# A change to a kernel

A Trainium2 kernel in raw Bass. Each change is traced through the code before it is run; then its result is given, and at the end why.

## The inputs

From the reference program:

~~~python
kernel_name = 'mk_seq_preln_d1_jaxref_r8_ae5e54'
~~~

The reference program's inputs, by name, type and shape:

~~~text
L0_attn_x: float32 [4, 512, 128]
L0_attn_Wd_q_w: float32 [128, 64]
L0_attn_Wd_q_b: float32 [64]
L0_attn_Wu_q_w: float32 [64, 128]
L0_attn_Wu_q_b: float32 [128]
L0_attn_Wq_r_w: float32 [64, 128]
L0_attn_Wq_r_b: float32 [128]
L0_attn_Wk_r_w: float32 [128, 128]
L0_attn_Wk_r_b: float32 [128]
L0_attn_Wd_kv_w: float32 [128, 64]
L0_attn_Wd_kv_b: float32 [64]
L0_attn_Wu_k_w: float32 [64, 128]
L0_attn_Wu_k_b: float32 [128]
L0_attn_Wu_v_w: float32 [64, 128]
L0_attn_Wu_v_b: float32 [128]
L0_attn_Wo_w: float32 [128, 128]
L0_attn_Wo_b: float32 [128]
L0_ffn_Wr: float32 [128, 64]
L0_ffn_br: float32 [64]
L0_ffn_Wup: float32 [64, 128, 32]
L0_ffn_bup: float32 [64, 32]
L0_ffn_Wgate: float32 [64, 128, 32]
L0_ffn_bgate: float32 [64, 32]
L0_ffn_Wdown: float32 [64, 32, 128]
L0_ffn_bdown: float32 [64, 128]
~~~

## The kernel

This version passes the check below. Parts that the changes do not touch are left out, as marked.

~~~python
from contextlib import ExitStack
import concourse.bass as bass
from concourse import mybir
F32 = mybir.dt.float32
BF16 = mybir.dt.bfloat16
I32 = mybir.dt.int32
ALU = mybir.AluOpType
ACT = mybir.ActivationFunctionType
AX = mybir.AxisListType.X
P = 128
B, S, D = 4, 512, 128
NT = S // P
H, HD = 16, 8
LAT = 64
E, HE = 64, 32
GRP, TOPK = 64, 16
TOK = B * S
BUDGET = TOK // GRP * TOPK
HALF = TOK // 2
NB = HALF // GRP
RUN = S // 2
NE = E * HE // P
EPT = P // HE
SCALE = 1.0 / float(H + LAT + LAT) ** 0.5
EPS = 1e-5
QROWS = 48
MROWS = 2
KST = QROWS + MROWS
NPRE, NPOST = 9, 7
NQ = 4
UQ = 2 * NT
NQUAD = B * NQ
ST_LAG = 28
PV_LAG = 5
PT = 8
SORT = [(m, d) for m in (2 ** k for k in range(1, 11)) for d in [0] + [m >> j for j in range(2, 11) if m >> j]]
STAGES_RUN = sum(m <= 256 for m, _ in SORT)
STAGES_PAIR = sum(m <= 512 for m, _ in SORT)
SLOTS = 16 * NQUAD + ST_LAG + 2 * PV_LAG + 2
EARLY = 3 * NE
EARLY_FIRST, EARLY_DIGIT, EARLY_COUNT = 30, 1, 2
DIRECT = 5
DIGITS = 8
WD, WKR, WKRS, WR, WO = 0, 128, 256, 384, 448
WUQ, WQR, WQRS = 0, 128, 256
WUK, WUV = 0, 128
CBD, CCQ, CAQ, CBQ, CCK, CAK, CBK, CUP, CGT = 0, 1, 2, 3, 4, 5, 6, 7, 23
KID, KCOS, KSIN = 0, 128, 640
KTRI, KBLK, KH01, KPAIR, KOTHER, KNEXT, KONE = 0, 128, 256, 384, 512, 640, 768
KEND = 896
def pre_base(b):
    return b * NPRE + max(b - 2, 0) * NPOST
def post_base(b):
    return min(b + 3, B) * NPRE + b * NPOST
def pre_slot(b, k):
    return 64 * (b - 1) + 8 + 3 * k if b else k - NPRE
POST_AT = [34, 37, 40, 43, 51, 54, 61]
def post_slot(b, k):
    return 64 * (b + 1) + POST_AT[k]
def nat_use(n):
    return n + max(0, (n + 12) // 16 - 1)
def mt_use(g):
    return min(16 * (g + 1) + 4, 16 * NQUAD) + g
def build(nc, x, wa, wb, cols, rows, wup, wgate, wdown, bdown, trig, cst, selc, kdig, out):
    ctx = ExitStack()
    with ctx:
        def sb(name, shape, dt=F32):
            return ctx.enter_context(nc.sbuf_tensor(name, shape, dt))
        def sem(name):
            return ctx.enter_context(nc.semaphore(name))
        parts_dram = nc.dram_tensor("parts_dram", (B, 2, 2, 3 * 8, 8 * S), BF16, kind="Internal").ap()
# ... lines 72 to 84 left out
        ident = trig_s[:, KID:KID + P]
        identb = sb("identb", [P, P], BF16)
        cosT, sinT = trig_s[:, KCOS:KCOS + S], trig_s[:, KSIN:KSIN + S]
        xin = sb("xin", [P, B, NT, P])
# ... lines 89 to 99 left out
        qst = sb("qst", [P, 2, 8, S], BF16)
        kst = sb("kst", [P, 2, 8, S], BF16)
        vaug = sb("vaug", [P, 2, NT, H, 32])
        mx = sb("mx", [P, 2, NT, 4])
# ... lines 104 to 117 left out
        other = pt_f[:, 0:HALF]
        kst_f = kst[:, :, :, :].rearrange("p a h t -> p (a h t)")
        fsp = kst_f[:, 0:3 * HALF].rearrange("p (c t) -> p c t", c=3)
        msf = kst_f[0:E, 3 * HALF:3 * HALF + 2 * TOK].bitcast(F32)
# ... lines 122 to 132 left out
        one = sb("one", [P, 16])
# ... lines 134 to 141 left out
        def tiles(flat, first, count):
            return [flat[:, S * k:S * k + S] for k in range(first, first + count)]
# ... lines 144 to 153 left out
        bank = [ctx.enter_context(nc.psum_tensor(f"bank{i}", [P, 512], F32)) for i in range(2)]
        stp = ctx.enter_context(nc.psum_tensor("stp", [P, 2, 2, S], F32))
        obank = ctx.enter_context(nc.psum_tensor("obank", [P, S], F32))
        misc = ctx.enter_context(nc.psum_tensor("misc", [P, 512], F32))
# ... lines 158 to 162 left out
        misc_filled = sem("misc_filled")
        misc_free = sem("misc_free")
        xn_ready = sem("xn_ready")
        var_ready = sem("var_ready")
# ... lines 167 to 205 left out
        def pre_bank(b, k):
            if b:
                return misc[:, :]
            return (misc[:, :], bank[0][:, :], bank[1][:, :], stp[:, 0, 0], stp[:, 0, 1], stp[:, 1, 0],
                    stp[:, 1, 1], obank[:, :], misc[:, :])[k]
        block = ctx.enter_context(nc.Block())
        def h2(q, g1):
            return 4 * (q // 2) + 2 * g1 + q % 2
        @block.sync
        def _(sp):
# ... lines 216 to 225 left out
            def stack(b):
                for a in range(2):
# ... lines 228 to 232 left out
                    if b < 2:
                        sp.wait_ge(vzero, 1)
                    if b >= 2 and a == 0:
                        sp.wait_ge(st_filled, 32 * (b - 1))
                    for hp in range(2):
                        for r0, reps in ((0, 3), (24, 2), (40, 1)):
# ... lines 239 to 243 left out
                            else:
                                part = 3 - reps
                                src = parts_dram[b, 1, hp, 8 * part:8 * part + 8]
                                sp.dma_start(kst[r:r + 8 * reps, b % 2],
                                             src.unsqueeze(0).broadcast_to([reps, 8, 8 * S]))\
                                  .then_inc(stacks_ready[b % 2], 16)
            def mrows(g):
                b, q = divmod(g, NQ)
                sp.wait_ge(nat_free, mt_use(g) + 1)
                for p in range(MROWS):
                    for hp in range(2):
                        a = h2(q, 0)
                        r, m = 64 * hp + QROWS + p, 4 * p + 2 * hp
                        sp.dma_start(qst[r:r + 1, b % 2, a:a + 3:2, :], mts[m:m + 2, g % 2, :])\
                          .then_inc(mrows_ready[g % 2], 16)
            stack(0)
            for b in range(B):
                for q in range(NQ):
                    if q == 2 and b + 1 < B:
                        stack(b + 1)
                    mrows(NQ * b + q)
# ... lines 265 to 287 left out
        def _(pool):
            steps = [0]
            def link(ins):
                steps[0] += 1
                ins.then_inc(pool_step, 1)
                pool.wait_ge(pool_step, steps[0])
            def rsqrt(k):
                pool.wait_ge(var_ready, k + 1)
                pool.tensor_tensor(rstd[:, :], vare[:, :], half_neg[:, :], ALU.pow).then_inc(rstd_ready, 1)
            link(pool.memset(half_neg[:, :], -0.5))
            rsqrt(0)
            pool.wait_ge(loaded_w, 96)
            pool.tensor_copy(identb[:, :], ident).then_inc(consts_ready, 1)
            pool.memset(vaug[:, :, :, :, :], 0.0).then_inc(pool_step, 1)
            steps[0] += 1
            pool.memset(kst[:, :, :, :], 1.0).then_inc(vzero, 1)
            pool.wait_ge(pool_step, steps[0])
            v = vaug[:, :, :, :, :].rearrange("p a k (f j) c -> p (a k f) j c", j=2)
            for j in range(2):
                pool.memset(v[:, :, j, 16 * j + 8:16 * j + 9], 1.0).then_inc(vzero, 1)
            def split(b):
                for a in range(2):
                    pool.wait_ge(misc_free, pre_base(b) + 5 + 3 * a)
                    link(pool.tensor_tensor(rope[:, a, 2], rope[:, a, 2], rope[:, a, 1], ALU.add))
                    pool.wait_ge(parts_stored[b - 1], 64)
                    link(pool.tensor_copy(parts[:, a, 0], rope[:, a, 2]))
                    link(pool.tensor_tensor(rope[:, a, 1], rope[:, a, 2], parts[:, a, 0], ALU.subtract))
                    link(pool.tensor_copy(parts[:, a, 1], rope[:, a, 1]))
                    pool.tensor_tensor(parts[:, a, 2], rope[:, a, 1], parts[:, a, 1], ALU.subtract)\
                        .then_inc(parts_ready, 1)
            def residual(b):
                pool.wait_ge(loaded_x[b], 16)
                if b:
                    pool.wait_ge(misc_free, post_base(b - 1) + 4)
                pool.tensor_tensor(xbo[:, :, :], xin[:, b],
                                   rows_s[:, 128:256].unsqueeze(1).broadcast_to([P, NT, P]), ALU.add)\
                    .then_inc(xbo_ready, 1)
            k = 1
# ... lines 326 to 339 left out
            pool.tensor_copy(sel_s[:, :], selc_s[0:96, :]).then_inc(consts_ready, 1)
            pool.wait_ge(pv_done, NT * NQUAD)
            pool.wait_ge(parts_stored[B - 1], 64)
            pool.wait_ge(misc_free, post_base(B - 1) + NPOST)
            for t in range(EARLY):
                pool.wait_ge(silu_done, t + 1)
                pool.wait_ge(gate_out, t + 1)
                pool.tensor_tensor(early_u[t], act_s[:, t % 2], u_s[:, t % 2], ALU.mult).then_inc(early_done, 1)
        @block.scalar
        def _(act):
            def pre_task(b, k):
                base = pre_base(b) + k + 1
                if k == 0:
                    act.wait_ge(misc_filled, base)
                    if b:
                        act.wait_ge(misc_free, base - 1)
                    nc.scalar.activation(xnT[:, :].rearrange("d (p i) -> d i p", i=NT),
                                         pre_bank(b, k).rearrange("d (i p) -> d i p", i=NT), ACT.Copy)\
                        .then_inc(misc_free, 1)
                if k == 1:
                    act.wait_ge(misc_filled, base)
                    nc.scalar.activation(ctT[:, :], pre_bank(b, k), ACT.Identity, bias=cols_s[:, CBD:CBD + 1])\
                        .then_inc(misc_free, 1)
            def post_task(b, k):
                base = post_base(b) + k + 1
                if k == 2:
                    act.wait_ge(misc_filled, base)
                    nc.scalar.activation(otT[:, :, :], misc[:, :], ACT.Copy).then_inc(misc_free, 1)
                if k == 4:
                    act.wait_ge(misc_filled, base)
                    nc.scalar.activation(x2T[:, S * b:S * b + S].rearrange("d (p i) -> d i p", i=NT),
                                         misc[:, :].rearrange("d (i p) -> d i p", i=NT), ACT.Copy)\
                        .then_inc(misc_free, 1)
                if k == 6:
                    act.wait_ge(misc_filled, base)
                    nc.scalar.activation(scT[:, RUN * b:RUN * b + RUN], misc[:, 0:RUN], ACT.Copy)\
                        .then_inc(misc_free, 1)
            def router_exp(b):
                act.wait_ge(logits_ready, b + 1)
                nc.scalar.activation(sc[:, :, :], sc[:, :, :], ACT.Exp).then_inc(rexp_ready, 1)
            def ffn_out(blk):
                act.wait_ge(down_done, NE * (blk + 1))
                if blk:
                    act.wait_ge(yt_filled, blk)
                nc.scalar.activation(yT, obank[:, :], ACT.Copy).then_inc(yT_ready, 1)
            for dst, src in ((trig_s[:, 0:KCOS], trig[:, 0:KCOS]), (wa_s[:, :], wa), (cols_s[:, :], cols), (wb_s[:, :], wb)):
                act.dma_start(dst, src).then_inc(loaded_w, 16)
            act.wait_ge(loaded_w, 96)
            for k in range(2):
                pre_task(0, k)
            for n in range(SLOTS + 64):
                u = (n - ST_LAG) // 2
                if (n - ST_LAG) % 2 == 0 and 0 <= u < UQ * NQUAD:
                    act.wait_ge(st_filled, u + 1)
                    if u >= PT:
                        act.wait_ge(pv_done, (u - PT) // 2 + 1)
                    nc.scalar.activation(pt[:, u % PT], stp[:, u % 2], ACT.Exp, scale=SCALE)\
                        .then_inc(exp_done, 1)
                if (n - ST_LAG) % 2 == 0 and u % UQ == 2 and (u // UQ) % 2 == 0 and 0 < u // UQ <= NQUAD:
                    g = u // UQ - 1
                    s = (g % NQ) // 2
                    act.wait_ge(pv_done, NT * (g + 1))
                    if g >= NQ:
                        act.wait_ge(misc_filled, post_base(g // NQ - 1) + s + 1)
                    nc.scalar.activation(osb[:, s], obank[:, :], ACT.Copy).then_inc(o_out, 1)
                for b in range(1, B):
                    for k in range(2):
                        if n == pre_slot(b, k):
                            pre_task(b, k)
                for b in range(B):
                    for k in (2, 4, 6):
                        if n == post_slot(b, k):
                            post_task(b, k)
                    if n == post_slot(b, 5) + 2:
                        router_exp(b)
            act.wait_ge(loaded_ffn, 112)
            act.wait_ge(pv_done, NT * NQUAD)
            for t in range(B * NE):
                n = t % NE
                act.wait_ge(up_filled, t + 1)
                if t >= 2:
                    act.wait_ge(early_done, min(t - 1, EARLY))
                if t >= EARLY + 2:
                    act.wait_ge(u_done, t - 1 - EARLY)
                nc.scalar.activation(act_s[:, t % 2], bank[t % 2][:, :], ACT.Silu,
                                     bias=cols_s[:, CUP + n:CUP + n + 1]).then_inc(silu_done, 1)
                if t < EARLY:
                    act.wait_ge(gate_filled, t + 1)
                    nc.scalar.activation(u_s[:, t % 2], stp[:, 0, t % 2], ACT.Identity,
                                         bias=cols_s[:, CGT + n:CGT + n + 1]).then_inc(gate_out, 1)
                if t == EARLY - 1:
                    for blk in range(EARLY // NE - 1):
                        ffn_out(blk)
                if t % NE == 1 and t > EARLY:
                    ffn_out(t // NE - 1)
            ffn_out(B - 1)
        @block.tensor
        def _(pe):
            def tile_w(c):
                return wa_s[:, c:c + P]
            def pre_task(b, k):
                base = pre_base(b) + k
                if b:
                    pe.wait_ge(misc_free, base)
                elif k:
                    pe.wait_ge(misc_free, min(k, 2))
                if k == 0:
                    pe.wait_ge(xn_ready, b + 1)
                    for i in range(NT):
                        last = nc.tensor.transpose(pre_bank(b, k)[:, P * i:P * i + P], xn[:, i], ident)
                elif k == 1:
                    last = nc.tensor.matmul(pre_bank(b, k), tile_w(WD), xnT[:, :], start=True, stop=True)
                elif k in (2, 3, 4):
                    c = (WQR, WQRS, WUQ)[k - 2]
                    last = nc.tensor.matmul(pre_bank(b, k), wb_s[0:64, c:c + P], ctT[0:64, :], start=True, stop=True)
                elif k in (5, 6):
                    last = nc.tensor.matmul(pre_bank(b, k), tile_w((WKR, WKRS)[k - 5]), xnT[:, :], start=True, stop=True)
                elif k == 7:
                    last = nc.tensor.matmul(pre_bank(b, k), wb_s[64:128, WUK:WUK + P], ctT[64:128, :],
                                            start=True, stop=True)
                else:
                    for i in range(NT):
                        last = nc.tensor.matmul(pre_bank(b, k)[:, P * i:P * i + P], ctT[64:128, P * i:P * i + P],
                                                wb_s[64:128, WUV:WUV + P], start=True, stop=True)
                last.then_inc(misc_filled, 1)
            def post_task(b, k):
                pe.wait_ge(misc_free, post_base(b) + k)
                if k in (0, 1):
                    pe.wait_ge(o_out, 2 * b + k + 1)
                    for i in range(NT):
                        last = nc.tensor.transpose(misc[:, P * i:P * i + P], osb[:, k, i::NT], ident)
                elif k == 2:
                    for i in range(NT):
                        last = nc.tensor.transpose(misc[:, P * i:P * i + P], ot[:, i], ident)
                elif k == 3:
                    for i in range(NT):
                        last = nc.tensor.matmul(misc[:, P * i:P * i + P], otT[:, i], tile_w(WO), start=True, stop=True)
                elif k == 4:
                    pe.wait_ge(xn2_ready, b + 1)
                    for i in range(NT):
                        last = nc.tensor.transpose(misc[:, P * i:P * i + P], xn[:, i], ident)
                elif k == 5:
                    for i in range(NT):
                        c = S * b + P * i
                        last = nc.tensor.matmul(misc[:, E * i:E * i + E], x2T[:, c:c + P], wa_s[:, WR:WR + E],
                                                start=True, stop=True)
                else:
                    pe.wait_ge(sc_ready, b + 1)
                    for i in range(NT):
                        r, c = 64 * (i // 2), P * (i % 2)
                        last = nc.tensor.matmul(misc[r:r + 64, c:c + P], sc[:, i], ident, start=True, stop=True)
                last.then_inc(misc_filled, 1)
            def nat(n):
                g, i = divmod(n, 16)
                b, q = divmod(g, NQ)
                t, g1, hp = i // 4, i // 2 % 2, i % 2
                if i == 0 and q == 0:
                    pe.wait_ge(stacks_ready[b % 2], 16 * 12 * (b // 2 + 1))
                use = nat_use(n)
                if use >= 2:
                    pe.wait_ge(nat_free, use - 1)
                r, h = 64 * hp, h2(q, g1)
                nc.tensor.matmul(bank[use % 2][:, :], qst[r:r + QROWS, b % 2, h, P * t:P * t + P],
                                 kst[r:r + QROWS, b % 2, h, :], start=True, stop=True).then_inc(nat_filled, 1)
            def max_rows(g):
                use = mt_use(g)
                pe.wait_ge(nat_free, use - 1)
                pe.wait_ge(mparts_ready, g + 1)
                o = bank[use % 2][0:4 * MROWS, 0:S // 2].bitcast(BF16)
                for t in range(NT):
                    last = nc.tensor.transpose(o[:, P * t:P * t + P],
                                               mpart[:, g % 2, t].rearrange("p a b -> p (a b)"), identb[:, :])
                last.then_inc(nat_filled, 1)
            def scores(u):
                g, k = divmod(u, UQ)
                b, q = divmod(g, NQ)
                kt, g1 = divmod(k, 2)
                if k == 0:
                    pe.wait_ge(mrows_ready[g % 2], 16 * 2 * MROWS * (g // 2 + 1))
                if u >= 2:
                    pe.wait_ge(exp_done, u - 1)
                h = h2(q, g1)
                for hp in range(2):
                    r = 64 * hp
                    last = nc.tensor.matmul(stp[:, u % 2, hp], kst[r:r + KST, b % 2, h, P * kt:P * kt + P],
                                            qst[r:r + KST, b % 2, h, :], start=True, stop=True)
                last.then_inc(st_filled, 1)
            def weigh(v):
                g, kt = divmod(v, NT)
                b, q = divmod(g, NQ)
                j = q % 2
                pe.wait_ge(exp_done, 2 * v + 2)
                if kt == 0:
                    pe.wait_ge(misc_free, pre_base(b) + NPRE)
                if kt == 0 and j == 0 and g:
                    pe.wait_ge(o_out, g // 2)
                for hp in range(2):
                    for g1 in range(2):
                        c = 32 * (2 * hp + g1)
                        last = nc.tensor.matmul(obank[c:c + 32, :], vaug[:, b % 2, kt, 8 * hp + h2(q, g1)],
                                                pt[:, (2 * v + g1) % PT, hp], start=(j == 0 and kt == 0),
                                                stop=(j == 1 and kt == NT - 1), tile_position=(0, c))
                last.then_inc(pv_done, 1)
            pe.wait_ge(loaded_w, 96)
            for k in range(NPRE):
                pre_task(0, k)
            pe.wait_ge(consts_ready, 1)
            pe.wait_ge(vzero, 3)
            for n in range(SLOTS + 64):
                if n < 16 * NQUAD:
                    nat(n)
                if n >= 16 and n % 16 == 3 and n // 16 <= NQUAD:
                    max_rows(n // 16 - 1)
                if (n - ST_LAG) % 2 == 0 and n >= ST_LAG:
                    u = (n - ST_LAG) // 2
                    if u < UQ * NQUAD:
                        scores(u)
                    if u >= PV_LAG and (u - PV_LAG) % 2 == 0 and u - PV_LAG < UQ * NQUAD:
                        weigh((u - PV_LAG) // 2)
                for b in range(1, B):
                    for k in range(NPRE):
                        if n == pre_slot(b, k):
                            pre_task(b, k)
                for b in range(B):
                    for k in range(NPOST):
                        if n == post_slot(b, k):
                            post_task(b, k)
            pe.wait_ge(loaded_ffn, 112)
            def up_gate(t):
                blk, n = divmod(t, NE)
                xb = x2T[:, S * blk:S * blk + S]
                if t >= 2:
                    pe.wait_ge(silu_done, t - 1)
                nc.tensor.matmul(bank[t % 2][:, :], wup_s[:, P * n:P * n + P], xb, start=True, stop=True)\
                    .then_inc(up_filled, 1)
                if t >= 2:
                    pe.wait_ge(gate_out, min(t - 1, EARLY))
                if t >= EARLY + 2:
                    pe.wait_ge(u_done, t - 1 - EARLY)
                nc.tensor.matmul(stp[:, 0, t % 2], wgate_s[:, P * n:P * n + P], xb, start=True, stop=True)\
                    .then_inc(gate_filled, 1)
            for t in range(EARLY_FIRST):
                up_gate(t)
            def summed(k, jobs):
                pe.wait_ge(rmat_in, k + 1)
                for c, w, mat, rhs in jobs:
                    last = nc.tensor.matmul(misc[:, c:c + w], cst_s[:, mat:mat + P], rhs, start=True, stop=True)
                last.then_inc(rmat_out, 1)
            for s in range(DIGITS):
                summed(s, [(0, 16, KONE, cnt[:, :])])
                for k in range(EARLY_DIGIT):
                    up_gate(EARLY_FIRST + s * EARLY_DIGIT + k)
            done = EARLY_FIRST + DIGITS * EARLY_DIGIT
            summed(DIGITS, [(0, 1, KONE, one[:, 0:1]), (1, NB, KTRI, eq[:, :]), (17, NB, KBLK, eq[:, :]),
                            (33, 1, KH01, one[:, 1:2])])
            pe.wait_ge(rmat_in, DIGITS + 2)
            nc.tensor.transpose(misc[0:1, 0:P], one[:, 4:5], ident).then_inc(rmat_out, 1)
            pe.wait_ge(rmat_in, DIGITS + 3)
            nc.tensor.transpose(misc[:, P:P + 1], trow[0:1, P:2 * P], ident[0:1, 0:1]).then_inc(rmat_out, 1)
            for k in range(EARLY_COUNT):
                up_gate(done + k)
            summed(DIGITS + 3, [(0, 2, KPAIR, one[:, 6:8]), (2, B, KOTHER, eqc[:, :]), (2 + B, B, KNEXT, eqc[:, :])])
            for t in range(done + EARLY_COUNT, EARLY):
                up_gate(t)
            pe.wait_ge(fsp_ready, 3)
            for k in range(B * NT):
                b, i = divmod(k, NT)
                for half in range(2):
                    r = 64 * half
                    last = nc.tensor.matmul(misc[r:r + 64, k:k + 1], ping[0][:, RUN * b + i:RUN * b + RUN:NT],
                                            cst_s[:, KBLK + r:KBLK + r + 1], start=True, stop=True)
            last.then_inc(den_done, 1)
            pe.wait_ge(loaded_ffn, 112)
            pe.wait_ge(consts_ready, 2)
            pe.wait_ge(gate_out, EARLY)
            def mask(t):
                blk, n = divmod(t, NE)
                if t >= 2:
                    pe.wait_ge(h_done, t - 1)
                if t == DIRECT:
                    pe.wait_ge(fs_ready, 16 * 14)
                if t < DIRECT:
                    for half in range(2):
                        r = 64 * half
                        for part in range(3):
                            last = nc.tensor.matmul(stp[:, 1 - half, t % 2, 0:RUN], sel_s[r:r + 32, P * n:P * n + P],
                                                    fsp[r:r + 32, part, RUN * blk:RUN * blk + RUN],
                                                    start=part == 0, stop=part == 2)
                else:
                    last = nc.tensor.matmul(stp[:, 1, t % 2], sel_s[:, P * (n % 8):P * (n % 8) + P],
                                            fs[:, n // 8, S * blk:S * blk + S], start=True, stop=True)
                last.then_inc(mask_filled, 1)
            def down(t):
                blk, n = divmod(t, NE)
                pe.wait_ge(h_done, t + 1)
                if n == 0 and blk:
                    pe.wait_ge(yT_ready, blk)
                if n == NE - 1:
                    nc.tensor.matmul(obank[:, :], bdown_s[:, :], msf[:, S * blk:S * blk + S], start=False, stop=False)
                nc.tensor.matmul(obank[:, :], wdown_s[:, n], h_s[:, t % 3], start=n == 0, stop=n == NE - 1)\
                    .then_inc(down_done, 1)
            def back(blk):
                pe.wait_ge(yT_ready, blk + 1)
                pe.wait_ge(y_ready, blk + 0) if blk else pe.wait_ge(den_done, 1)
                for i in range(NT):
                    last = nc.tensor.transpose(misc[:, P * i:P * i + P], vaug_f[:, 7, i::NT], ident)
                last.then_inc(yt_filled, 1)
            for t in range(B * NE):
                blk, n = divmod(t, NE)
                if t >= EARLY:
                    up_gate(t)
                mask(t)
                if t >= 2:
                    down(t - 2)
                if n == 5 and blk:
                    back(blk - 1)
            down(B * NE - 2)
            down(B * NE - 1)
            back(B - 1)
        @block.vector
        def _(dve):
            steps = [0]
            V = nc.vector
            def link(ins):
                steps[0] += 1
                ins.then_inc(dve_step, 1)
                dve.wait_ge(dve_step, steps[0])
            def norm_stats(src):
                for i in range(NT):
                    last = V.bn_stats(stats[:, i], src[:, i])
                link(last)
                for i in range(NT):
                    last = V.bn_aggr(mv[:, i], stats[:, i])
                link(last)
                V.tensor_scalar(vare[:, :], mv[:, :, 1], EPS, None, ALU.add).then_inc(var_ready, 1)
            def norm_apply(src, k):
                dve.wait_ge(rstd_ready, k + 1)
                for i in range(NT):
                    last = V.tensor_scalar(xn[:, i], src[:, i], mv[:, i, 0:1], rstd[:, i:i + 1],
                                           ALU.subtract, ALU.mult)
                return last
            first_norm, second_norm = (0, 1, 2, 4), (3, 5, 6, 7)
            def pre_stats(b):
                dve.wait_ge(loaded_x[b], 16)
                norm_stats(xin[:, b])
            def pre_norm(b):
                norm_apply(xin[:, b], first_norm[b]).then_inc(xn_ready, 1)
            def pre_task(b, k):
                dve.wait_ge(misc_filled, pre_base(b) + k + 1)
                if k in (2, 3, 5, 6):
                    a, c = divmod(k - 2, 3)
                    if b:
                        dve.wait_ge(parts_ready, 2 * (b - 1) + a + 1)
                    col = ((CAQ, CBQ), (CAK, CBK))[a][c]
                    V.scalar_tensor_tensor(out=rope[:, a, c], in0=pre_bank(b, k), scalar=cols_s[:, col:col + 1],
                                           in1=(cosT, sinT)[c], op0=ALU.add, op1=ALU.mult).then_inc(misc_free, 1)
                elif k in (4, 7):
                    a = (k - 4) // 3
                    col = (CCQ, CCK)[a]
                    dve.wait_ge(misc_free, pre_base(b) + k)
                    V.scalar_tensor_tensor(out=rope[:, a, 2], in0=pre_bank(b, k), scalar=cols_s[:, col:col + 1],
                                           in1=rope[:, a, 0], op0=ALU.add, op1=ALU.add).then_inc(misc_free, 1)
                elif k == 8:
                    dve.wait_ge(vzero, 3)
                    if b >= 2:
                        dve.wait_ge(pv_done, NT * NQ * (b - 1))
                    m = pre_bank(b, k).rearrange("p (k f j d) -> p (k f) j d", k=NT, j=2, d=HD)
                    bv = rows_s[:, 0:128].rearrange("p (f j d) -> p f j d", j=2, d=HD)
                    vv = vaug[:, b % 2].rearrange("p k (f j) c -> p k f j c", j=2)
                    mm = pre_bank(b, k).rearrange("p (k f j d) -> p k f j d", k=NT, j=2, d=HD)
                    for j in range(2):
                        last = V.tensor_tensor(vv[:, :, :, j, 16 * j:16 * j + HD], mm[:, :, :, j, :],
                                               bv[:, :, j, :].unsqueeze(1).broadcast_to([P, NT, H // 2, HD]), ALU.add)
                        if j == 0:
                            link(last)
                    last.then_inc(misc_free, 1)
            def split_first(a):
                link(V.tensor_tensor(rope[:, a, 2], rope[:, a, 2], rope[:, a, 1], ALU.add))
                link(V.tensor_copy(parts[:, a, 0], rope[:, a, 2]))
                link(V.tensor_tensor(rope[:, a, 1], rope[:, a, 2], parts[:, a, 0], ALU.subtract))
                link(V.tensor_copy(parts[:, a, 1], rope[:, a, 1]))
                V.tensor_tensor(parts[:, a, 2], rope[:, a, 1], parts[:, a, 1], ALU.subtract).then_inc(parts_ready, 1)
            def post_task(b, k):
                if k in (0, 1, 3, 5):
                    dve.wait_ge(misc_filled, post_base(b) + k + 1)
                if k in (0, 1):
                    m = misc[:, :].rearrange("p (r c) -> p r c", c=16)
                    link(V.reciprocal(rden[:, k], m[:, :, 8]))
                    V.tensor_tensor(ot[:, :, 64 * k:64 * k + 64].rearrange("p i (r d) -> p i r d", d=HD),
                                    misc[:, :].rearrange("p (i r c) -> p i r c", i=NT, c=16)[:, :, :, 0:HD],
                                    rden[:, k].rearrange("p (i r) -> p i r", i=NT)
                                    .unsqueeze(3).broadcast_to([P, NT, 8, HD]), ALU.mult).then_inc(misc_free, 1)
                elif k == 3:
                    dve.wait_ge(xbo_ready, b + 1)
                    V.tensor_tensor(x2[:, b], misc[:, :].rearrange("p (i d) -> p i d", d=P), xbo[:, :, :], ALU.add)\
                        .then_inc(misc_free, 1)
                    dve.wait_ge(misc_free, post_base(b) + k + 1)
                    norm_stats(x2[:, b])
                elif k == 5:
                    V.tensor_tensor(sc[:, :, :], misc[:, 0:NT * E].rearrange("p (i e) -> p i e", e=E),
                                    rows_s[:, 256:320].unsqueeze(1).broadcast_to([P, NT, E]), ALU.add)\
                        .then_inc(misc_free, 1)
                    dve.wait_ge(misc_free, post_base(b) + k + 1)
                    link(V.tensor_reduce(srow[:, 0], sc[:, :, :], AX, ALU.max))
                    V.tensor_tensor(sc[:, :, :], sc[:, :, :], srow[:, 0].unsqueeze(2).broadcast_to([P, NT, E]),
                                    ALU.subtract).then_inc(logits_ready, 1)
            def router_norm(b):
                dve.wait_ge(rexp_ready, b + 1)
                link(V.tensor_reduce(srow[:, 1], sc[:, :, :], AX, ALU.add))
                link(V.reciprocal(srow[:, 2], srow[:, 1]))
                V.tensor_tensor(sc[:, :, :], sc[:, :, :], srow[:, 2].unsqueeze(2).broadcast_to([P, NT, E]),
                                ALU.mult).then_inc(sc_ready, 1)
            def row_max(n):
                g, i = divmod(n, 16)
                t, c = i // 4, 2 * (i % 2) + i // 2 % 2
                use = nat_use(n)
                dve.wait_ge(nat_filled, use + 1)
                V.tensor_reduce(mx[:, g % 2, t, c:c + 1], bank[use % 2][:, :], AX, ALU.max).then_inc(nat_free, 1)
            def max_parts(g):
                dve.wait_ge(nat_free, nat_use(16 * g + 15) + 1)
                if g >= 2:
                    dve.wait_ge(nat_filled, mt_use(g - 2) + 1)
                m = mx[:, g % 2]
                link(V.tensor_scalar(mpart[:, g % 2, :, 0], m, -1.0, None, ALU.mult))
                V.scalar_tensor_tensor(out=mpart[:, g % 2, :, 1], in0=m, scalar=-1.0, in1=mpart[:, g % 2, :, 0],
                                       op0=ALU.mult, op1=ALU.subtract).then_inc(mparts_ready, 1)
            def max_rows(g):
                use = mt_use(g)
                dve.wait_ge(nat_filled, use + 1)
                if g >= 2:
                    dve.wait_ge(mrows_ready[g % 2], 32 * MROWS * (g // 2))
                V.tensor_copy(mts[:, g % 2, :], bank[use % 2][0:4 * MROWS, 0:S // 2].bitcast(BF16))\
                    .then_inc(nat_free, 1)
            def exchange(top_d, low_d, top_s, low_s):
                V.tensor_tensor(top_d, top_s, low_s, ALU.max)
                link(V.tensor_tensor(low_d, top_s, low_s, ALU.min))
# ... lines 776 to 788 left out
            def sort_b(b, ks):
                dve.wait_ge(misc_free, post_base(b) + NPOST)
                for k in ks:
                    sort_stage(k, RUN * b, RUN * b + RUN)
            def merge(b2, ks):
                for k in ks:
                    sort_stage(k, S * (b2 - 1), S * b2)
            pre_stats(0)
            pre_norm(0)
            dve.wait_ge(loaded_w, 96)
            for k in range(2, NPRE):
                pre_task(0, k)
                if k in (4, 7):
                    dve.wait_ge(misc_free, k + 1)
                    split_first(k // 7)
            for n in range(SLOTS + 64):
                if n < 16 * NQUAD:
                    row_max(n)
                if n % 16 == 15 and n // 16 < NQUAD:
                    max_parts(n // 16)
                if n >= 16 and n % 16 == 3 and n // 16 <= NQUAD:
                    max_rows(n // 16 - 1)
                for b in range(B - 1):
# ... lines 812 to 816 left out
                for b in range(1, B):
                    if n == pre_slot(b, 0) - 4:
                        pre_stats(b)
                    if n == pre_slot(b, 0) - 2:
                        pre_norm(b)
                    for k in range(2, NPRE):
                        if n == pre_slot(b, k) + 1:
                            pre_task(b, k)
# ... lines 825 to 854 left out
            def ask():
                asks[0] += 1
                V.engine_nop().then_inc(rmat_in, 1)
                dve.wait_ge(rmat_out, asks[0])
            for s in range(DIGITS):
                link(V.tensor_tensor(cand[:, :], kdig_s[:, s], prefix[:, :].broadcast_to([P, 16]), ALU.bitwise_or))
                link(V.tensor_tensor(ge[:, :, :], gsum[:, :].unsqueeze(1).broadcast_to([P, 16, NB]),
                                     cand[:, :].bitcast(F32).unsqueeze(2).broadcast_to([P, 16, NB]), ALU.is_ge))
                link(V.tensor_reduce(cnt[:, :], ge[:, :, :], AX, ALU.add))
                ask()
                link(V.scalar_tensor_tensor(out=pick[:, :], in0=misc[:, 0:16], scalar=float(BUDGET),
                                            in1=cand[:, :].bitcast(F32), op0=ALU.is_ge, op1=ALU.mult))
                link(V.tensor_reduce(prefix[:, :].bitcast(F32), pick[:, :], AX, ALU.max))
# ... lines 868 to 870 left out
            ask()
            link(V.tensor_copy(rt[:, 0:34], misc[:, 0:34]))
            V.tensor_scalar(one[:, 2:3], rt[:, 0:1], -1.0, float(BUDGET), ALU.mult, ALU.add)
            link(V.tensor_tensor_scan(gr[:, 0], rt[:, 17:33], rt[:, 17:33], 0.0, ALU.add, ALU.max))
# ... lines 875 to 884 left out
            ask()
            link(V.tensor_copy(trow[:, 0:P], misc[0:1, 0:P]))
            for k in range(2):
                last = V.tensor_tensor(trow[:, P + E * k:P + E * k + E], trow[:, 0:E], trow[:, E:P], ALU.min)
            link(last)
            ask()
            link(V.tensor_copy(one[:, 5:6], misc[:, P:P + 1]))
            V.tensor_scalar(ping[0][:, :], scT[:, :], one[:, 5:6], None, ALU.is_gt, ALU.add, accum_out=one[:, 6:7])
            link(V.tensor_scalar(ping[1][:, :], scT[:, :], one[:, 5:6], None, ALU.is_equal))
            link(V.tensor_reduce(eqc[:, :], ping[1][:, :].rearrange("p (b t) -> p b t", b=B), AX, ALU.add))
            ask()
            link(V.tensor_copy(rt[:, 0:2 + 2 * B], misc[:, 0:2 + 2 * B]))
            link(V.scalar_tensor_tensor(out=one[:, 9:10], in0=rt[:, 1:2], scalar=float(GRP), in1=rt[:, 0:1],
                                        op0=ALU.mult, op1=ALU.subtract))
# ... lines 899 to 901 left out
            o_ = other[:, :].rearrange("p (b t) -> p b t", b=B)
            link(V.tensor_tensor(o_, o_, eqo[:, 1].unsqueeze(2).broadcast_to([P, B, RUN]), ALU.add))
            link(V.scalar_tensor_tensor(out=other[:, :], in0=other[:, :], scalar=one[:, 9:10], in1=ping[1][:, :],
                                        op0=ALU.is_le, op1=ALU.mult))
# ... lines 906 to 913 left out
            dve.wait_ge(den_done, 1)
            link(V.tensor_scalar(rtok[:, :], misc[:, 0:NT * B], 1e-6, None, ALU.add))
            link(V.reciprocal(rtok[:, :], rtok[:, :]))
            def finish(blk):
                dve.wait_ge(yt_filled, blk + 1)
                if blk >= 2:
                    dve.wait_ge(stored[blk % 2], 16 * (blk // 2))
                for i in range(NT):
                    k = NT * blk + i
                    last = V.scalar_tensor_tensor(out=y_s[:, blk % 2, i], in0=misc[:, P * i:P * i + P],
                                                  scalar=rtok[:, k:k + 1], in1=x2[:, blk, i],
                                                  op0=ALU.mult, op1=ALU.add)
                last.then_inc(y_ready, 1)
            for t in range(B * NE):
# ... lines 928 to 949 left out
                else:
                    V.tensor_tensor(h_s[:, t % 3], stp[:, 1, t % 2], u, ALU.mult).then_inc(h_done, 1)
                if n == 6 and blk:
                    finish(blk - 1)
            finish(B - 1)
    return nc
def kernel(**inputs):
# ... lines 957 to 977 left out
    one = np.float32(1)
# ... lines 979 to 985 left out
    same = half[:, None] == half[None, :]
# ... lines 987 to 991 left out
        np.ones((P, P))], axis=1).astype(np.float32)
# ... lines 993 to 997 left out
    kdig = np.array([[k << (4 * (DIGITS - 1 - s)) for k in range(8 if s == 0 else 16)] + [0] * (8 if s == 0 else 0)
                     for s in range(DIGITS)], np.int32)
    kdig = np.broadcast_to(kdig.reshape(1, -1), (P, DIGITS * 16))
    arrays = dict(x=f["L0_attn_x"], wa=wa, wb=wb, cols=cols, rows=rows, wup=wup, wgate=wgate, wdown=wdown,
                  bdown=m["bdown"], trig=trig, cst=cst, selc=selc, kdig=kdig)
    arrays = {k: np.ascontiguousarray(v) for k, v in arrays.items()}
    nc = bacc.Bacc("TRN2", target_bir_lowering=False, num_devices=1)
    args = [nc.dram_tensor(k, v.shape, mybir.dt.from_np(v.dtype), kind="ExternalInput").ap() for k, v in arrays.items()]
    out = nc.dram_tensor("out", (B, S, D), F32, kind="ExternalOutput").ap()
# ... lines 1007 to 1010 left out
~~~

## The check

Each version is built for the chip and then run in the instruction-level simulator with its race detector on. The run must end, and the outputs must be finite and agree with the reference within bounds. A version can fail by a data race, a semaphore race, a deadlock, NaN or inf, wrong values, a read of memory that it has not written, or a refusal by the build. The simulator fills memory that was never written with NaN and refuses most reads of bytes that still belong to an earlier tile.

## Change 1, to the kernel above

~~~diff
--- before.py
+++ after.py
@@ -545,7 +545,15 @@
                 pre_task(0, k)
             pe.wait_ge(consts_ready, 1)
             pe.wait_ge(vzero, 3)
+            used = [NPRE, 0]
+            def keep_clock(n):
+                if n - used[1] >= 3 and n < 16 * NQUAD:
+                    pe.wait_ge(misc_free, used[0])
+                    for k in range(1):
+                        nc.tensor.matmul(misc[:, 0:512], kst[0:KST, 0, 0, 0:P], kst[0:KST, 0, 0, 0:512],
+                                         start=True, stop=True)
             for n in range(SLOTS + 64):
+                keep_clock(n)
                 if n < 16 * NQUAD:
                     nat(n)
                 if n >= 16 and n % 16 == 3 and n // 16 <= NQUAD:
@@ -554,16 +562,19 @@
                     u = (n - ST_LAG) // 2
                     if u < UQ * NQUAD:
                         scores(u)
-                    if u >= PV_LAG and (u - PV_LAG) % 2 == 0 and u - PV_LAG < UQ * NQUAD:
+                    if u >= PV_LAG and (u - PV_LAG) % 4 == 0 and u - PV_LAG < UQ * NQUAD:
                         weigh((u - PV_LAG) // 2)
+                        weigh((u - PV_LAG) // 2 + 1)
                 for b in range(1, B):
                     for k in range(NPRE):
                         if n == pre_slot(b, k):
                             pre_task(b, k)
+                            used[:] = used[0] + 1, n
                 for b in range(B):
                     for k in range(NPOST):
                         if n == post_slot(b, k):
                             post_task(b, k)
+                            used[:] = used[0] + 1, n
             pe.wait_ge(loaded_ffn, 112)
             def up_gate(t):
                 blk, n = divmod(t, NE)
~~~

### Trace

1. The hunks in order.
   - Hunk 1 adds `used = [NPRE, 0]` and `keep_clock(n)`. This is a PE matmul into bank `misc[:, 0:512]` with operands `kst[0:KST, 0, 0, ...]`, after `pe.wait_ge(misc_free, used[0])`. It has no increment.
   - Hunk 1 also calls `keep_clock(n)` at the head of each slot.
   - Hunk 2 issues `weigh` in pairs when `(u - PV_LAG) % 4 == 0`. It touches `obank`, `pt`, `vaug`, `exp_done` and `pv_done`.
   - Hunk 2 also sets `used[:] = used[0] + 1, n` after each pre and post task.

2. Legality of the new matmul. The stationary operand is 50 partitions by 128 columns and the moving operand is 50 by 512, both BF16 in SBUF and both starting at partition 0. The output is 128 by 512 fp32, which is one 2 KiB bank. The Trainium skill's PSUM page caps a matmul output at one bank, and this fits exactly.

3. Are the bytes written before the first read? Pool memsets all of `kst` to 1.0, and PE waits `vzero >= 3`. Rows 0 to 47 of half 0 are then filled by `stack(0)`. The first active call is n=3 (3 - 0 >= 3), which follows `nat(0)` with its `stacks_ready[0] >= 192`. Rows 48 and 49 still hold the memset ones. The first read is sound.

4. Does the dummy overwrite a live `misc`? `used[0]` starts at 9, and every misc task adds one fill and one free.
   - Batch 1 pre tasks run at n=8, 11, ..., 32, taking it to 18.
   - Batch 2 pre tasks run at 72, ..., 96, taking it to 27, which equals `post_base(0)` = 3*9.
   - Post 0 tasks run at 98, 101, 104, 107, 115, 118, 125, taking it to 34, which equals `pre_base(3)` = 27 + 7.
   
   The waited value is therefore the one at which every earlier consumer has read the bank. The next real task follows the dummy on PE. The skill's TensorE page has matmuls start and complete in program order, and the real tasks use `start=True` or transposes that overwrite. The contents are safe, and so is the bank against an ACT or DVE read.

5. Can that earlier wait deadlock? With a task at slot s, the first dummy comes at s+3, before `nat(s+3)`. DVE consumes a pre task at s+1 after `row_max(s+1)`, whose `nat` is already issued. ACT consumes at s, after an exp whose scores PE has issued. `pre_task(2, 8)` on DVE at n=97 waits `pv_done >= 16`. The pair `weigh(14)`, `weigh(15)` now sits at u=33, n=94, so that closes. The slots of the DVE post tasks are left out (in lines 825 to 854), so this part stays partly open. The printed consumers make no cycle.

6. Paired `weigh`, first trip. At u=5, `weigh(0)` needs `exp_done >= 2` and `weigh(1)` needs 4, meaning exp index 3. `scores(3)` was issued two units earlier.
   - Before the next pair at u=9, `scores(9)` needs `exp_done >= 8`, up to exp 7. That has no `pv_done` wait because u < PT.
   - Middle, pair at u=37: `weigh(16)` needs 34, `weigh(17)` needs 36 (exp 35), and `scores(35)` is already issued. Before the pair at u=41, `scores(41)` needs exp 39, which waits `pv_done >= (39-8)//2+1 = 16`. Eighteen are issued by then.
   - Last: u=129 gives `weigh(62)` and `weigh(63)`, needing 126 and 128, with scores ending at u=127. All 64 are issued, and n=286 is inside the loop.

7. Does pairing disturb `obank`? The ACT copy for g=1 runs at u=18 and waits `pv_done >= 8`. `weigh(7)` is at u=17. `weigh(8)` at u=21 waits `o_out >= 1`. Since v is even in each pair, `kt == 0` is always the first of its pair, so the guards still precede the first write. `pt` slots are held by the `pv_done` wait with u - PT, which follows real completions. This hunk is clean.

8. Who else writes `kst[0:50, 0, 0]` later? `stack(b)` writes `kst[r:r + 8 * reps, b % 2]` from the SP queue, so `stack(2)` refills half 0. Its printed reader guard is `sp.wait_ge(st_filled, 32 * (b - 1))`, that is 32, which `scores(31)` reaches at n=28+62=90. Batch 1 uses half 1, so the old readers of half 0 were all finished by then. The dummy always indexes half 0.

9. When does `stack(2)` run against the dummies? SP reaches it after `mrows(5)`, which needs `nat_free >= mt_use(5) + 1`, given by the DVE `max_rows(5)` at n=99. The DMAs are thus in flight after n=99. They need only be complete at `nat(128)`, which waits `stacks_ready[0] >= 16*12*2 = 384`.
   - Dummies fire where n - used[1] >= 3: n=101, 104, 107, 110 to 115, 118, 121 to 125, and 128 (128 - 125 = 3).
   - `keep_clock(128)` comes before `nat(128)`, so even it precedes the wait that covers the refill.

10. Does anything else order them? The dummy carries no increment. Later PE increments could cover it only if SP waited for one before issuing `stack(2)`, but its printed waits stop at n=90 and n=99 progress. In the other direction, `keep_clock` waits only on `misc_free`, which says nothing of the stack DMAs. `mrows_ready` for g=6 follows them on the SP queue, but the skill's DMA page says one queue gives no completion order. Lines 228 to 232 and 239 to 243 of `stack` are left out. A hidden wait there would have to name progress past n=128, which `nat(128)` itself blocks until the stack lands, so no such wait can exist in a kernel that ends. The pair stays unordered. `stack(0)` is closed by step 3. `stack(3)` goes to half 1 and does not touch these bytes.

11. Effect on values: the dummy result in `misc` is never consumed, so output numbers would not shift, and the bytes are always initialised. The fault is the unordered read of `kst` half 0, rows 0 to 47, head 0, against the DMA write of the same rows for batch 2. It exists on every schedule. The possible deadlock over left-out post slots ranks below it. The forecast is a data race report.

Verdict before the run: it fails with a data race (chance of passing: 4 in 100).

### Result

The version failed with a data race.

~~~text
PsumBankConflict: PSUM bank conflict (core 0): PE WRITE(misc) and the earlier PE WRITE(misc) both use PSUM bank 7, partitions 0-31, and nothing orders them: the earlier instruction is PE instruction #73 and engine PE is only synchronized with PE instructions through #69. PSUM collision: two Tensor Engine matmuls from different row tiles (stationary operands at SBUF partitions 0 and 64, tiling mode 64x128) write the same PSUM bank quadrant (partitions 0-127 and 0-127) without ordering. The PE array runs different row tiles of one tiling mode concurrently; on trn2 this is NRT error 1004 (PSUM_COLLISION) at 4 or more fp32 columns per matmul and silently wrong sums at 1-2 columns.
Prior Instruction I-1421 :  PE Matmult wait:S[misc_free]>=16 out=[dt.float32@misc_set:[[512, 128], [1, 512]]] in=[dt.bfloat16@kst_set:[[8192, 50], [1, 512]], dt.bfloat16@kst_set:[[8192, 50], [1, 128]]] start_tensor_calc=True stop_tensor_calc=True tile_size=(64, 128) tile_position=(0, 0) 
Current Instruction I-1425 :  PE Matmult wait:S[misc_free]>=16 out=[dt.float32@misc_set:[[512, 128], [1, 512]]] in=[dt.float32@ctT_set+32768:[[512, 64], [1, 512]], dt.float32@wb_s_set+24576:[[384, 64], [1, 128]]] start_tensor_calc=True stop_tensor_calc=True tile_size=(64, 128) tile_position=(64, 0)  update:S[misc_filled]++1
~~~

## Trying a fix

The message names two PE writes of misc, bank 7: the prior reads kst over 50 partitions at tile position (0, 0), the current reads ctT and wb_s over 64 at (64, 0). Both wait misc_free>=16, so they are keep_clock(29), three slots after k=6 at n=26, and pre_task(1, 7) at n=29, where pre_base(1) + 7 = 16. No wait separates these two row tiles; kst[0:KST] in the new matmul set it off. The same slip awaits k=8 at n=32. A repair needs a dummy spanning all 128 rows. identb does so, is ready by consts_ready, and also avoids the kst refill of step 9. Four 128-column pieces keep the 512 columns; a semaphore on the dummy would leave that refill race.

~~~diff
--- before.py
+++ after.py
@@ -550,6 +550,6 @@
                 if n - used[1] >= 3 and n < 16 * NQUAD:
                     pe.wait_ge(misc_free, used[0])
-                    for k in range(1):
-                        nc.tensor.matmul(misc[:, 0:512], kst[0:KST, 0, 0, 0:P], kst[0:KST, 0, 0, 0:512],
+                    for k in range(4):
+                        nc.tensor.matmul(misc[:, P * k:P * k + P], identb[:, :], identb[:, :],
                                          start=True, stop=True)
             for n in range(SLOTS + 64):
~~~

A 128-row dummy is not in the tiling mode of the 64-row tasks at partition 64, and the message names different row tiles of one tiling mode. identb is constant through the loop, so the refill of kst by stack(2) meets no dummy. No allocation or semaphore is added. The remaining risk is the early misc_free wait against the left-out DVE post slots, which could deadlock if a consumer runs three or more slots late; that is judged unlikely. Chance of passing: 85 in 100.

The patched version passed the check.

The run confirms that with `identb` operands the slot loop ends and the check accepts it; the patched version was not run on a chip. The patch cures the fault and keeps the dummies and the paired `weigh`, replacing one 512-column matmul with four of 128 columns. "A repair needs a dummy spanning all 128 rows" is too strong: a wait on the dummy's completion would also order these writes. The deadlock forecast guessed at left-out DVE slots.

## Why change 1 failed

The message and the Trainium skill's PSUM page give the rule: different row tiles of one tiling mode must not write one bank quadrant without synchronization. Before the change, each task that writes `misc` in the slot loop waited for the consumer's `misc_free`, which follows the previous task's `misc_filled`; a dummy without an increment is outside that chain. A chip is exposed too if the writes overlap; whether they would, with `nat(29)` between them, is not run.

The trace in hindsight. The outcome was forecast by a wrong cause: steps 8 to 11 blame `kst` against `stack(2)`, while the message names two PE writes to `misc`. Step 4 decided the miss. It argues from PE program order and ends "The contents are safe", but the PSUM page excepts writes from different row tiles. Step 2 had noted "starting at partition 0" without drawing the tile from it. Step 11's "output numbers would not shift" rests on step 4 and loses its support with it.

The second race is likely but not run. Its slots recount correctly, 99 and 128, yet step 10 reasons around left-out `stack` lines, and step 11's "on every schedule" is unproven. The patched version no longer reads `kst` in the dummy, so it lacks that pair. Step 5's doubt over left-out post slots is settled by the patched version: it keeps the same `misc_free` wait, the same slots and the paired `weigh`, and its run ended.

To carry over. When a matmul is added to a PSUM bank that other matmuls write, and no wait orders it against them, compare the start partitions and row counts of their SBUF operands: PE queue order does not protect one bank quadrant from two different row tiles of one tiling mode.
